# A change to a kernel

A Trainium2 kernel in raw Bass. Each change is traced through the code before it is run; then its result is given, and at the end why.

## The inputs

From the reference program:

~~~python
kernel_name = 'mk_prb_d2_jaxref_r8_5c1fb0'
~~~

The reference program's inputs, by name, type and shape:

~~~text
L0_attn_x: float32 [16, 256, 128]
L0_attn_q_w: float32 [128, 128]
L0_attn_q_b: float32 [128]
L0_attn_k_w: float32 [128, 128]
L0_attn_k_b: float32 [128]
L0_attn_v_w: float32 [128, 128]
L0_attn_v_b: float32 [128]
L0_attn_out_w: float32 [128, 128]
L0_attn_out_b: float32 [128]
L0_attn_proj: float32 [32, 8]
L0_attn_gamma: float32 [128]
L0_attn_beta: float32 [128]
L0_ffn_wqkv: float32 [2, 128, 1536]
L0_ffn_q_scale: float32 [2, 64]
L0_ffn_k_scale: float32 [2, 64]
L0_ffn_wo: float32 [2, 512, 128]
L0_ffn_ln_g: float32 [2, 128]
L0_ffn_ln_b: float32 [2, 128]
L0_ffn_w1: float32 [2, 128, 682]
L0_ffn_b1: float32 [2, 682]
L0_ffn_w2: float32 [2, 341, 128]
L0_ffn_b2: float32 [2, 128]
L1_attn_Wk: float32 [128, 128]
L1_attn_bk: float32 [128]
L1_attn_Wq: float32 [128, 128]
L1_attn_bq: float32 [128]
L1_attn_Wv: float32 [128, 128]
L1_attn_bv: float32 [128]
L1_attn_Wo: float32 [128, 128]
L1_attn_bo: float32 [128]
L1_ffn_Wr: float32 [128, 8]
L1_ffn_rb: float32 [8]
L1_ffn_W1: float32 [8, 128, 256]
L1_ffn_W2: float32 [8, 256, 128]
L1_ffn_W3: float32 [8, 128, 256]
L1_ffn_Ws1: float32 [128, 256]
L1_ffn_Ws2: float32 [256, 128]
L1_ffn_Ws3: float32 [128, 256]
~~~

## The kernel

This version passes the check below. Parts that the changes do not touch are left out, as marked.

~~~python
from contextlib import ExitStack
import numpy as np
import concourse.bass as bass
from concourse import mybir
ALU = mybir.AluOpType
ACT = mybir.ActivationFunctionType
AX = mybir.AxisListType
F32 = mybir.dt.float32
BF16 = mybir.dt.bfloat16
I32 = mybir.dt.int32
P = 128
BATCHES, SEQ, D = 16, 256, 128
G = 2
T = G * SEQ
TT = T // P
TURNS = BATCHES // G
FH, FD, FM = 16, 8, 32
LH, LD, WIN, DEPTH = 8, 64, 64, 2
INNER = LH * LD
# ... lines 20 to 22 left out
EX, EH = 8, 256
# ... lines 24 to 27 left out
COUNTS = {
    "xnT_ps": 1, "favor_qk_ps": 2, "favor_map_ps": 8, "favor_v_ps": 1, "favor_score_ps": 32,
    "favor_pv": 8, "favor_den": 2, "favor_out_ps": 1,
    "loc_raw_ps": 16, "loc_ss_ps": 4, "loc_sum_ps": 2, "loc_rT_ps": 2, "loc_rb_ps": 8, "loc_v_ps": 8,
# ... lines 32 to 38 stand in the diff
    "loc_sq": 16, "loc_ss": 2, "loc_rT": 2, "loc_v": 8, "loc_nmT": 4, "loc_p": 32,
    "glu_h": 4, "glu_sq": 2, "glu_gain": 1, "glu_gate": 6,
# ... lines 41 to 44 left out
    "loc_rec": 8, "loc_o": 8, "loc_x": 4, "loc_lo": 4, "glu_lo": 1,
    "glu_cen": 1, "glu_var": 2, "glu_rs": 2, "glu_hn": 1, "glu_gs": 3, "glu_as": 3, "glu_hid": 6, "glu_x": 1,
    "x1": 1, "xn2": 1, "att_v": 1, "att_rec": 2, "att_mx": 32, "att_nm": 1, "att_o": 2, "route_l": 1, "route_w": 1,
# ... lines 48 to 52 left out
LOADS = {
    "first": ("ident", "cols"),
# ... lines 55 to 61 stand in the diff
    f, b = np.float32, mybir.dt.np(BF16)
    p = np.arange(P)
    c = {}
    c["ident"] = np.eye(P, dtype=f)
    c["ident4"] = np.tile(np.eye(P), (1, 4)).astype(b)
    c["block8"] = ((p[:, None] % 32) // FD == p[None, :] // FM).astype(f)
    tri = (p[:, None] <= p[None, :]).astype(f)
    c["causal"] = np.concatenate([tri, np.ones((P, P), f), tri], 1)
# ... lines 70 to 73 left out
    c["winmask"] = np.concatenate([np.where(o, 0, NEG) for o in (ok0, ok1)] * G, 1).astype(b)
    kk, qq = p[:, None], np.arange(192)[None, :]
    band = np.where((qq >= kk) & (qq <= kk + WIN), 0, NEG)
    c["bandmask"] = np.concatenate([band, band[:, :P]], 1).astype(b)
    nr = np.zeros((P, 2, P))
    for g in range(2):
        nr[p % 32 // 2 == g, g] = 1
    c["nmrow"] = nr.astype(b)
    ss = np.zeros((P, 2, 32))
    for g in range(2):
        ss[p, g, 4 * g + p // 32] = 1
    c["sumrow"] = ss.astype(f)
    sc = np.zeros((P, 16))
# ... lines 87 to 89 left out
    c["sumcol"] = sc.astype(f)
    hs = np.zeros((16, 4, P))
# ... lines 92 to 94 left out
    c["headrow"] = np.tile(hs, (3, 1, 1)).astype(b)
    c["ones2"] = np.ones((2, AH * T // 2), b)
# ... lines 97 to 102 stand in the diff
    c["rank"] = np.tile(EX - np.arange(EX, dtype=f), (P, 1))
    half = np.arange(0, LD, 2, dtype=f)
    inv = (f(1) / f(10000.0) ** (half / f(LD))).astype(f)
    t = np.arange(SEQ, dtype=f)
    fr = (t[:, None] * inv[None]).astype(f)
    base = (half + f(0.4 * LD)) / f(1.4 * LD)
    sc = (base[None] ** ((t - SEQ // 2) / f(WIN // 2))[:, None]).astype(f)
    tabs = [np.cos(fr) * sc * f(8), np.sin(fr) * sc * f(8), np.cos(fr) / sc, np.sin(fr) / sc]
    c["rotary"] = np.stack([np.tile(x.T, (4, 1)) for x in tabs], 1).astype(f)
    return c
def build(nc, w, x, out):
    with ExitStack() as ctx:
        def sb(name, shape, dt=F32):
            return ctx.enter_context(nc.sbuf_tensor(name, shape, dt))
        bank = [ctx.enter_context(nc.psum_tensor(f"bank{i}", [P, 512], F32)) for i in range(8)]
        sem = {n: ctx.enter_context(nc.semaphore(n)) for n in COUNTS}
# ... lines 119 to 125 left out
        W = {}
# ... lines 127 to 138 left out
        w1s = W["w1"]
        b1s = sb("b1s", [P, DEPTH * 6])
# ... lines 141 to 146 stand in the diff
        mv = sb("mv", [P, TT, 2])
        st_in = sb("st_in", [P, TT, 6])
# ... lines 149 to 152 left out
        hT = sb("hT", [P, G, SEQ + 1])
# ... lines 154 to 160 left out
        ftm = sb("ftm", [P, TT, D])
        heads = sb("heads", [P, G, 2 * SEQ])
# ... lines 163 to 168 left out
        lv = sb("lv", [P, TT, INNER])
# ... lines 170 to 174 left out
        cen = sb("cen", [P, T])
        csq = lsq[:, 0, :]
# ... lines 177 to 196 left out
        xw = [cen[:], xB[:]]
# ... lines 198 to 203 left out
        rsm = sb("rsm", [P, 8, TT])
        silu = sb("silu", [P, 2, T])
# ... lines 206 to 219 stand in the diff
                   "loc_sT": "quad", "loc_wo": "quad", "loc_den": "norm", "final": "acc",
                   "route_T": "seven", "moe_g": "seven", "moe_w": "seven", "moe_u": "seven", "att_max": "seven",
                   "att_nmT": "seven", "favor_qk": "seven", "favor_v": "spare", "att_v": "acc", "att_sT": "five", "loc_pv": "norm", "loc_nmT": "rows", "favor_out": "norm"}
        turns_of = {n: 0 for n in RINGS}
# ... lines 224 to 230 stand in the diff
            last_in[i] = (freed_by, count, ahead, last_in[i] if i in last_in else None)
        def favor_jobs(*slot):
            if slot in FAVOR_AT:
                quad = FAVOR_AT[slot]
                if quad % 4 == 0:
                    job("favor_pv", quad // 4, "favor_att", quad // 4 + 1)
                for n in range(4 * quad, 4 * quad + 4):
# ... lines 238 to 243 left out
                job("moe_u", n, "moe_h", n + 1)
        for l in range(DEPTH):
# ... lines 246 to 256 stand in the diff
            favor_jobs(l, "sums")
            job("loc_rT", l, "loc_rT", l + 1)
# ... lines 259 to 262 left out
            for g in range(2):
                for i in range(4):
                    job("loc_max", 8 * l + 4 * g + i, "loc_mx", 8 * l + 4 * g + (i if g == 0 else (i + 1) % 4) + 1)
# ... lines 266 to 280 left out
            if l == 0:
                favor_jobs(l, "mean")
                job("glu_mean", l, "glu_cen", l + 1)
                job("glu_var", l, "glu_var", l + 1)
                favor_jobs(l, "var")
                job("glu_rb", l, "glu_hn", l + 1)
                favor_jobs(l, "gain")
# ... lines 288 to 290 left out
            else:
                job("glu_cen", 0, "glu_sq", 2)
                for c in range(3):
# ... lines 294 to 296 left out
                        job("glu_var", 1, "glu_var", 2)
                    if c == 1:
# ... lines 299 to 311 stand in the diff
            for pair in MAX_AT[q][part] if q in MAX_AT else ():
                for i in (2 * pair, 2 * pair + 1):
# ... lines 314 to 341 left out
        def bank_of(name, k=0):
            return bank[AT[name, k][0]]
        def counters(eng, it):
            def now(name, count):
                return COUNTS[name] * (it + 1) + count
            def prior(name, count=None):
                return COUNTS[name] * it + (COUNTS[name] if count is None else count)
            def freed(name, k=0):
                i, before, ahead = AT[name, k]
                by, count, turn, held = before if before else last_in[i]
                if turn and before and it + 1 == TURNS and not ahead:
                    by, count, turn, held = held
                turn += it - ahead - (0 if before else 1)
                return sem[by], max(COUNTS[by] * (turn + 1) + count, 1)
# ... lines 356 to 359 left out
        def _(sp):
            sp.dma_start(x_in[:], x[0]).then_inc(x_in_sem, 16)
            for group, names in LOADS.items():
                for n in names:
                    if n in ("wqkv0", "wqkv1"):
                        l = ("wqkv0", "wqkv1").index(n)
                        sp.dma_start(W["wqkv"][:, l, :], w["wqkv"][:, l, :]).then_inc(loaded[group], 16)
# ... lines 367 to 398 left out
            sp.wait_ge(stored, 16 * (TURNS + 1))
        @block.gpsimd
        def _(pool):
            nc.gpsimd.memset(hT[:], 0.0).then_inc(started, 1)
# ... lines 403 to 411 left out
            for it in range(TURNS):
                now, prior, freed = counters(pool, it)
                def rotate(l):
                    for p, (qk, g) in enumerate(PAIRS):
                        m, c = 4 * l + p, 4 * qk + 2 * g
                        pool.wait_ge(sem["loc_c"], now("loc_c", 2 * m + 2))
                        nc.gpsimd.tensor_tensor(lc[:, c, :], lc[:, c, :], lsb[2 * (m % 2)],
                                                ALU.subtract).then_inc(sem["loc_rot"], 1)
# ... lines 420 to 428 left out
                for q in range(1, EX + 1):
                    pool.wait_ge(sem["moe_w"], now("moe_w", q))
                    if q >= 3:
                        pool.wait_ge(sem["moe_u_ps"], now("moe_u_ps", 2 * q - 2))
                    nc.gpsimd.tensor_tensor(xw[q % 2], xn2T[:], wide_w[q % 2], ALU.mult).then_inc(sem["moe_xw"], 1)
                    if q == 1:
                        pool.wait_ge(sem["att_part2"], now("att_part2", 1))
                        nc.gpsimd.tensor_tensor(parts[:, :, 2, :], arest, parts[:, :, 1, :],
                                                ALU.subtract).then_inc(sem["att_part3"], 1)
        @block.tensor
        def _(pe):
            mm = nc.tensor.matmul
            I = W["ident"]
# ... lines 442 to 477 left out
            def early_value(it, j):
                now, prior, freed = counters(pe, it)
                pe.wait_ge(sem["hT"], now("hT", 2))
                pe.wait_ge(*freed("loc_v", j))
                b, t = divmod(j, 2)
                mm(bank_of("loc_v", j)[:], hT[:, b, t * P:(t + 1) * P],
                   W["wqkv"][:, 0, 2 * INNER:3 * INNER], start=True, stop=True).then_inc(sem["loc_v_ps"], 1)
# ... lines 485 to 492 left out
            def att_project(it, b):
                now, prior, freed = counters(pe, it)
                pe.wait_ge(sem["att_o"], now("att_o", b + 1))
# ... lines 496 to 510 left out
            pe.wait_ge(sem["loc_v"], COUNTS["loc_v"] + EARLY)
# ... lines 512 to 517 left out
            pe.wait_ge(*arrived("tables"))
            for it in range(TURNS):
# ... lines 520 to 531 left out
                def favor_score(quad):
# ... lines 533 to 536 left out
                    for k in range(4):
                        pe.wait_ge(*freed("favor_score", 4 * quad + k))
# ... lines 539 to 546 left out
                def favor_pv(quad):
# ... lines 548 to 552 left out
                    pe.wait_ge(sem["favor_p"], now("favor_p", 4 * quad + 4))
# ... lines 554 to 560 left out
                def favor_den(b):
                    pe.wait_ge(sem["favor_sums"], now("favor_sums", b + 1))
                    mm(bank_of("favor_pv", b)[:], W["den"][:], heads[:, b, :], start=True, stop=True).then_inc(
# ... lines 564 to 580 left out
                for l in range(DEPTH):
                    h = hT[:, :, 0:SEQ]
                    pe.wait_ge(sem["hT"], now("hT", 2 + l))
                    if l:
                        pe.wait_ge(sem["glu_lo"], now("glu_lo", 1))
                    if it == 0 and l == 0:
                        pe.wait_ge(sem["xnT"], now("xnT", 1))
                        pe.wait_ge(sem["favor_qk"], now("favor_qk", 2))
                        pe.wait_ge(sem["loc_v"], now("loc_v", EARLY))
                    def sums(g):
# ... lines 591 to 593 left out
                        for qk in range(2):
                            for ab in range(2):
                                r0 = 64 * qk + 32 * ab
# ... lines 597 to 602 stand in the diff
                            pe.wait_ge(*freed("loc_raw", n))
                            mm(bank_of("loc_raw", n)[:], W["wqkv"][:, l, c * P:(c + 1) * P], h,
                               start=True, stop=True).then_inc(sem["loc_raw_ps"], 1)
                        if l == 0 and p % 2 == 0:
                            favor_map(p // 2)
# ... lines 608 to 625 stand in the diff
                        last = mm(bank_of("loc_sum", l)[:, j * 16:j * 16 + 16], lsq[:, 0, j * P:(j + 1) * P],
                                  W["sumcol"][:], start=True, stop=True)
                    last.then_inc(sem["loc_sum_ps"], 1)
                    values(3)
                    favor_heads(l, "sums")
# ... lines 631 to 633 left out
                    for j in range(TT):
                        last = nc.tensor.transpose(o[:, j * P:(j + 1) * P],
                                                   lr3[:, j, :, :].rearrange("p a h -> p (a h)"),
                                                   W["ident4"][:, 0:P])
# ... lines 638 to 640 left out
                    for p in range(4):
                        pe.wait_ge(*freed("loc_rb", 4 * l + p))
                        o = bank_of("loc_rb", 4 * l + p)
                        mm(o[:], W["headrow"][:, p, :], lrT[:], start=True, stop=True).then_inc(sem["loc_rb_ps"], 1)
                        favor_heads(l, "rb", p)
                    for g in range(2):
                        k = 8 * l + 4 * g
                        for i in range(4):
                            pe.wait_ge(*freed("loc_max", k + i))
# ... lines 650 to 703 left out
                    def loc_pv(k):
# ... lines 705 to 714 left out
                        pe.wait_ge(*freed("loc_pv", k))
                        pe.wait_ge(sem["loc_v"], now("loc_v", TT * (l + 1)))
# ... lines 717 to 723 left out
                        last.then_inc(sem["loc_pv"], 1)
                    for n in range(5):
# ... lines 726 to 734 left out
                        if n >= 1:
                            loc_pv(k - 1)
                    if it == 0 and l == 0:
                        pe.wait_ge(*arrived("rest"))
                    for b in range(G):
# ... lines 740 to 746 left out
                    if l == 0:
                        favor_heads(l, "mean")
                        pe.wait_ge(*freed("glu_mean", l))
# ... lines 750 to 756 stand in the diff
                        for j in range(TT):
                            last = mm(o[:, j:j + 1], csq[:, j * P:(j + 1) * P], W["mean"][:, 0:1], start=True, stop=True)
                        last.then_inc(sem["glu_var_ps"], 1)
                        favor_heads(l, "var")
# ... lines 761 to 763 left out
                        for j in range(TT):
                            last = mm(o[:, j * P:(j + 1) * P], rs[:, j:j + 1].broadcast_to([P, P]), I[:],
                                      start=True, stop=True)
                        last.then_inc(sem["glu_rb_ps"], 1)
                        favor_heads(l, "gain")
                        pe.wait_ge(sem["glu_hn"], now("glu_hn", l + 1))
                        for c, (r0, m) in enumerate(HC):
                            pe.wait_ge(*freed("glu_g", 3 * l + c))
                            o = bank_of("glu_g", 3 * l + c)
                            mm(o[0:m, :], w1s[:, l, HID + r0:HID + r0 + m], cen[:], start=True, stop=True).then_inc(sem["glu_g_ps"], 1)
                            pe.wait_ge(*freed("glu_a", 3 * l + c))
                            o = bank_of("glu_a", 3 * l + c)
                            mm(o[0:m, :], w1s[:, l, r0:r0 + m], cen[:], start=True, stop=True).then_inc(sem["glu_a_ps"], 1)
                    else:
                        pe.wait_ge(*freed("glu_cen"))
                        for b in range(G):
                            pe.wait_ge(sem["glu_h"], now("glu_h", 3 + b))
                            pe.wait_ge(sem["loc_lo"], now("loc_lo", 3 + b))
# ... lines 782 to 784 left out
                        for c, (r0, m) in enumerate(HC):
# ... lines 786 to 791 left out
                            if c == 0:
                                pe.wait_ge(*freed("glu_var", 1))
                                o = bank_of("glu_var", 1)
                                pe.wait_ge(sem["glu_sq"], now("glu_sq", 2))
# ... lines 796 to 813 left out
                    else:
                        for j in range(TT):
                            mm(o[:, j * P:(j + 1) * P], xB[:, j * P:(j + 1) * P], I[:], start=(j == 0), stop=False,
                               skip_group_check=True)
                        pe.wait_ge(sem["favor_done"], now("favor_done", 1))
                        for j in range(TT):
                            mm(o[:, j * P:(j + 1) * P], I[:], x1[:, j, :], start=False, stop=False, skip_group_check=True)
# ... lines 821 to 825 left out
                    last.then_inc(sem["glu_out_ps"], 1)
                    if l == 0:
# ... lines 828 to 834 stand in the diff
                transpose4(o, ftm, "xn2T_ps")
                pe.wait_ge(sem["xn2T"], now("xn2T", 1))
# ... lines 837 to 841 left out
                last.then_inc(sem["route_ps"], 1)
# ... lines 843 to 848 left out
                for j in range(TT):
                    last = mm(o[:, j * P:(j + 1) * P], xn2T[:, j * P:(j + 1) * P], W["aw"][:, 2, :],
# ... lines 851 to 857 stand in the diff
                        pe.wait_ge(*freed("moe_g", n))
                        mm(bank_of("moe_g", n)[:], W["mw3"][:, ORDER[q], i * P:(i + 1) * P], xn2T[:],
                           start=True, stop=True).then_inc(sem["moe_g_ps"], 1)
                def expert_weight(q):
                    pe.wait_ge(*freed("moe_w", q))
                    pe.wait_ge(sem["route_T"], now("route_T", 1))
                    mm(bank_of("moe_w", q)[:], W["pick"][:, ORDER[q]:ORDER[q] + 1].broadcast_to([3 * EX, P]), wT,
                       start=True, stop=True).then_inc(sem["moe_w_ps"], 1)
                def expert_unit(q):
                    if q:
                        pe.wait_ge(sem["moe_xw"], now("moe_xw", q))
                    for i in range(2):
                        n = 2 * q + i
                        pe.wait_ge(*freed("moe_u", n))
                        mm(bank_of("moe_u", n)[:], W["mw1"][:, ORDER[q], i * P:(i + 1) * P], xw[q % 2] if q else xn2T[:],
                           start=True, stop=True).then_inc(sem["moe_u_ps"], 1)
                def expert_out(q):
# ... lines 875 to 882 left out
                    last.then_inc(sem["moe_out_ps"], 1)
# ... lines 884 to 954 left out
                def att_pv(quad):
                    b, i = divmod(quad, 4)
                    if i == 0:
                        pe.wait_ge(*freed("att_pv", b))
                        pe.wait_ge(sem["att_v"], now("att_v", 1))
                    o = bank_of("att_pv", b)
                    pe.wait_ge(sem["att_p"], now("att_p", 4 * quad + 4))
                    side = i // 2 * SEQ
                    for kt in range(2):
                        for j in range(4):
                            last = mm(o[32 * j:32 * j + 32, side:side + SEQ], avz[:, 2 * b + kt, 4 * i + j, :],
                                      apr[(4 * quad + j) % 8][:, kt * SEQ:(kt + 1) * SEQ],
                                      start=(i == 0 and kt == 0), stop=(i == 3 and kt == 1), skip_group_check=True)
# ... lines 968 to 975 stand in the diff
                    if pair >= 2 and pair % 2 == 1:
                        att_pv((pair - 3) // 2)
                    if pair == 12:
                        att_den(0)
                att_project(it, 0)
# ... lines 981 to 987 stand in the diff
            A = nc.scalar.activation
            for n in reversed(COUNTS):
# ... lines 990 to 992 left out
            def shifted(src, name, k):
                A(hT[0:64, :, 0:SEQ], src[0:64, :].rearrange("p (b t) -> p b t", b=G), ACT.Copy).then_inc(sem[name], 1)
                A(hT[64:P, :, 1:SEQ + 1], src[64:P, :].rearrange("p (b t) -> p b t", b=G), ACT.Copy).then_inc(sem[name], 1)
            def turn_input(it):
                now, prior, freed = counters(act, it)
                act.wait_ge(sem["xnT_ps"], now("xnT_ps", 1))
                shifted(bank_of("xnT"), "hT", 0)
                A(xnT[:], bank_of("xnT")[:], ACT.Copy).then_inc(sem["xnT"], 1)
            def early_value(it, j):
                now, prior, freed = counters(act, it)
                act.wait_ge(sem["loc_v_ps"], now("loc_v_ps", j + 1))
                A(lv[:, j, :], bank_of("loc_v", j)[:], ACT.Copy).then_inc(sem["loc_v"], 1)
# ... lines 1005 to 1010 left out
            def queries(it):
# ... lines 1012 to 1017 left out
                for i in range(2):
                    act.wait_ge(sem["favor_qk"], now("favor_qk", i + 1))
                    A(fsq[:, i, :], fqk[:, i, :], ACT.Square).then_inc(sem["favor_sq"], 1)
            turn_input(0)
            for j in range(EARLY):
                early_value(0, j)
            act.wait_ge(prep, 1)
            queries(0)
            act.wait_ge(prep, 13)
# ... lines 1027 to 1038 stand in the diff
                            for i in range(c - 1, c + 3):
                                act.wait_ge(sem["favor_map_ps"], now("favor_map_ps", i + 1))
                                A(phi[:, i, :], bank_of("favor_map", i)[:], ACT.Exp, bias=phibias[:, 0:1]).then_inc(
# ... lines 1042 to 1053 stand in the diff
                        spread_values("favor_v")
                    act.wait_ge(sem["loc_rT_ps"], now("loc_rT_ps", l + 1))
                    A(lrT[:], bank_of("loc_rT", l)[0:48, 0:256].bitcast(BF16), ACT.Copy).then_inc(sem["loc_rT"], 1)
# ... lines 1057 to 1059 left out
                    A(heads[:, l, :], bank_of("favor_pv", l)[:], ACT.Copy).then_inc(sem["favor_sums"], 1)
                    for k in range(16 * l, 16 * l + 16):
                        if k % 8 == 0:
                            g = k // 8 % 2
                            act.wait_ge(sem["loc_nmT_ps"], now("loc_nmT_ps", 2 * l + g + 1))
                            A(lnmT[:, g, :], bank_of("loc_nmT", 2 * l + g)[:, 0:256].bitcast(BF16), ACT.Copy).then_inc(
                                sem["loc_nmT"], 1)
                        act.wait_ge(sem["loc_sT_ps"], now("loc_sT_ps", k + 1))
                        if k >= 8:
                            act.wait_ge(sem["loc_pv"], now("loc_pv", k // 4 - 1))
                        A(lp[k % 8], bank_of("loc_sT", k)[:, 0:LSPAN], ACT.Exp).then_inc(sem["loc_p"], 1)
                    A(warm[:], W["ident"][:, 0:1], ACT.Gelu)
                    for b in range(G):
                        t = slice(b * SEQ, (b + 1) * SEQ)
# ... lines 1074 to 1081 stand in the diff
                            if n >= 2:
                                act.wait_ge(sem["glu_hid"], now("glu_hid", n - 1))
                            A(gate[0:m, n % 2, :], bank_of("glu_g", n)[0:m, :], ACT.Gelu,
                                    bias=b1s[0:m, 6 * l + 2 * c + 1:6 * l + 2 * c + 2]).then_inc(sem["glu_gate"], 1)
                    else:
                        act.wait_ge(sem["glu_cen_ps"], now("glu_cen_ps", 1))
                        A(csq, bank_of("glu_cen")[:], ACT.Square).then_inc(sem["glu_sq"], 1)
                        act.wait_ge(sem["glu_rb_ps"], now("glu_rb_ps", 2))
                        A(cen[:], bank_of("glu_rb", 1)[:], ACT.Copy).then_inc(sem["glu_gain"], 1)
# ... lines 1091 to 1095 left out
                    if l == 0:
                        act.wait_ge(sem["glu_x"], now("glu_x", 1))
                        A(hT[64:P, :, 1:SEQ + 1], xB[64:P, :].rearrange("p (b t) -> p b t", b=G), ACT.Copy).then_inc(
                            sem["hT"], 1)
                if it + 1 < TURNS:
                    turn_input(it + 1)
                if it + 1 < TURNS:
# ... lines 1103 to 1108 stand in the diff
                    act.wait_ge(sem["att_qk_ps"], now("att_qk_ps", i + 1))
                    A(aqk[:, i, :], bank_of("att_qk", i)[:], ACT.Identity, bias=apb[:, i:i + 1],
# ... lines 1111 to 1115 left out
                A(parts[:, :, 0, :], aqk, ACT.Copy).then_inc(sem["att_part1"], 1)
                A(warm[:], W["ident"][:, 0:1], ACT.Silu)
                def gates(q):
                    for n in (2 * q, 2 * q + 1):
                        act.wait_ge(sem["moe_g_ps"], now("moe_g_ps", n + 1))
# ... lines 1121 to 1123 left out
                def widen(q):
                    act.wait_ge(sem["moe_w_ps"], now("moe_w_ps", q))
                    if q >= 3:
                        act.wait_ge(sem["moe_xw"], now("moe_xw", q - 2))
# ... lines 1128 to 1134 stand in the diff
                act.wait_ge(sem["favor_pv"], now("favor_pv", 8))
                spread_values("att_v")
                widen(1)
                act.wait_ge(sem["att_rest"], now("att_rest", 1))
                A(parts[:, :, 1, :], arest, ACT.Copy).then_inc(sem["att_part2"], 1)
                gates(1)
                for q in range(2, EX + 1):
                    widen(q)
                    gates(q)
                    if q == EX:
                        act.wait_ge(sem["att_nmT_ps"], now("att_nmT_ps", 1))
                        act.wait_ge(sem["nm_out"], prior("nm_out"))
                        A(anmT[:], bank_of("att_nmT")[0:2 * AH, 0:256].bitcast(BF16), ACT.Copy).then_inc(sem["att_nmT"], 1)
                A(warm[:], W["ident"][:, 0:1], ACT.Exp)
                if it + 1 < TURNS:
                    queries(it + 1)
                for k in range(G * AH):
                    act.wait_ge(sem["att_sT_ps"], now("att_sT_ps", k + 1))
                    if k >= 8:
                        act.wait_ge(sem["att_pv"], now("att_pv", k // 4 - 1))
                    A(apr[k % 8], bank_of("att_sT", k)[:], ACT.Exp).then_inc(sem["att_p"], 1)
                    if k == 21:
                        act.wait_ge(sem["att_pv"], now("att_pv", 4))
                        act.wait_ge(sem["favor_out_ps"], now("favor_out_ps", 1))
                        A(heads[:, 0, :], bank_of("att_pv", 0)[:], ACT.Copy).then_inc(sem["att_sums"], 1)
                act.wait_ge(sem["att_pv"], now("att_pv", 8))
                A(heads[:, 1, :], bank_of("att_pv", 1)[:], ACT.Copy).then_inc(sem["att_sums"], 1)
        @block.vector
        def _(dve):
# ... lines 1164 to 1167 left out
            def link(ins):
                step[0] += 1
                ins.then_inc(sem["vec_step"], 1)
                dve.wait_ge(sem["vec_step"], COUNTS["vec_step"] + step[0])
# ... lines 1172 to 1235 left out
            def tables(l):
# ... lines 1237 to 1267 left out
            dve.wait_ge(*arrived("tables"))
            for it in range(TURNS):
# ... lines 1270 to 1272 left out
                def favor_out(b):
                    share = ftm[:].rearrange("p t d -> p (t d)")
                    dve.wait_ge(sem["favor_den"], now("favor_den", b + 1))
                    link(V.reciprocal(share, bank_of("favor_pv", b)[:]))
                    V.tensor_tensor(heads[:, b, :], heads[:, b, :], share, ALU.mult).then_inc(sem["favor_att"], 1)
                def favor_heads(*slot):
                    if slot in FAVOR_AT:
                        quad = FAVOR_AT[slot]
                        if quad >= 2:
                            dve.wait_ge(sem["favor_pv"], now("favor_pv", quad - 1))
# ... lines 1283 to 1286 left out
                for l in range(DEPTH):
                    if it == 0 and l == 1:
                        dve.wait_ge(*arrived("rest"))
                    for p, (qk, g) in enumerate(PAIRS):
# ... lines 1291 to 1296 left out
                        if p == 0:
                            if l:
                                dve.wait_ge(sem["loc_sT_ps"], now("loc_sT_ps", 16))
                            else:
                                dve.wait_ge(sem["att_pv"], prior("att_pv"))
# ... lines 1302 to 1321 left out
                    V.tensor_tensor(lr3[:, :, 2, :], rest, lr3[:, :, 1, :], ALU.subtract).then_inc(sem["loc_rs"], 1)
# ... lines 1323 to 1331 left out
                    for g in range(2):
# ... lines 1333 to 1335 left out
                            V.tensor_reduce(lmx[:, :, i, g], bank_of("loc_max", 8 * l + h)[:].rearrange("p (j k) -> p j k", j=TT),
                                            AX.X, ALU.max).then_inc(sem["loc_mx"], 1)
# ... lines 1338 to 1341 left out
                        V.scalar_tensor_tensor(lo, mx, -1.0, hi, ALU.mult, ALU.subtract).then_inc(sem["loc_nm"], 1)
                    favor_out(l)
                    for n in range(4):
# ... lines 1345 to 1347 left out
                        V.reciprocal(lrec[:, k % 2, :], bank_of("loc_den", k)[:, 0:SEQ]).then_inc(sem["loc_rec"], 1)
                        dve.wait_ge(sem["loc_rec"], now("loc_rec", k + 1))
                        dve.wait_ge(sem["loc_pv"], now("loc_pv", k + 1))
# ... lines 1351 to 1354 left out
                        if k == 5:
# ... lines 1356 to 1361 left out
                            if it + 1 < TURNS:
                                input_scale(it + 1)
                    for b in range(G):
# ... lines 1365 to 1368 left out
                        dve.wait_ge(sem["loc_x"], now("loc_x", n + 1))
                        V.tensor_copy(hT[0:64, b, 0:SEQ], xB[0:64, t]).then_inc(sem["loc_lo"], 1)
# ... lines 1371 to 1382 stand in the diff
                        link(V.tensor_scalar(ra[:, TT:2 * TT], mv[:, :, 1], 1e-6, None, ALU.add))
                        for j in range(TT):
                            ins = V.scalar_tensor_tensor(res[:, j, :], res[:, j, :], mv[:, j, 0:1], W["rows"][:, 2, :],
                                                         ALU.subtract, ALU.mult)
# ... lines 1387 to 1390 left out
                    rsqrt(2 * TT if l or it + 1 < TURNS else TT).then_inc(sem["glu_rs"], 1)
                    if l == 0 and it + 1 < TURNS:
                        dve.wait_ge(sem["glu_rs"], now("glu_rs", 1))
                        input_root()
                    favor_heads(l, "var")
# ... lines 1396 to 1402 left out
                    if l == 0:
                        dve.wait_ge(sem["glu_rb_ps"], now("glu_rb_ps", l + 1))
                        V.tensor_tensor(cen[:], cen[:], bank_of("glu_rb", l)[:], ALU.mult).then_inc(sem["glu_hn"], 1)
# ... lines 1406 to 1441 left out
                    if l == 0:
# ... lines 1443 to 1445 left out
                        V.tensor_copy(hT[0:64, :, 0:SEQ], xB[0:64, :].rearrange("p (b t) -> p b t", b=G)).then_inc(
                            sem["glu_lo"], 1)
                norm(bank_of("glu_out", 1)[:].rearrange("p (t d) -> p t d", t=TT), ftm, 1e-5).then_inc(sem["xn2"], 1)
                dve.wait_ge(sem["route_ps"], now("route_ps", 1))
                R = [route[:, i, :].rearrange("p (t e) -> p t e", t=TT) for i in range(10)]
                wide = lambda a: a.unsqueeze(2).broadcast_to([P, TT, EX])
# ... lines 1452 to 1470 left out
                V.tensor_tensor(rsm[:, 3, :], rsm[:, 7, :], rsm[:, 0, :], ALU.subtract).then_inc(sem["route_d"], 1)
# ... lines 1472 to 1484 left out
                V.tensor_tensor(wf3[:, :, 2, :], rest, wf3[:, :, 1, :], ALU.subtract).then_inc(sem["route_w"], 1)
                dve.wait_ge(sem["att_part1"], now("att_part1", 1))
                V.tensor_tensor(arest, aqk, parts[:, :, 0, :], ALU.subtract).then_inc(sem["att_rest"], 1)
                def expert_hidden(q):
                    for n in (2 * q, 2 * q + 1):
                        dve.wait_ge(sem["moe_u_ps"], now("moe_u_ps", n + 1))
                        dve.wait_ge(sem["moe_silu"], now("moe_silu", n + 1))
                        if q >= 2:
                            dve.wait_ge(sem["moe_out_ps"], now("moe_out_ps", q - 1))
# ... lines 1494 to 1513 left out
                V.scalar_tensor_tensor(anm[:, :, 1, :], amx[:], -1.0, anm[:, :, 0, :], ALU.mult,
                                       ALU.subtract).then_inc(sem["att_nm"], 1)
                expert_hidden(EX)
                for b in range(G):
                    share = ftm[:].rearrange("p t d -> p (t d)")
# ... lines 1519 to 1527 stand in the diff
def kernel(**inputs):
# ... lines 1529 to 1533 left out
    def spread(v):
        return np.broadcast_to(v, (P,) + v.shape)
# ... lines 1536 to 1540 left out
    def sides(m):
        n = m.shape[1]
        o = np.zeros((2, 4, 2, 16, n), np.float32)
# ... lines 1544 to 1562 left out
    wqkv = g("L0_ffn_wqkv").transpose(1, 0, 2)
# ... lines 1564 to 1599 left out
~~~

## The check

Each version is built for the chip and then run in the instruction-level simulator with its race detector on. The run must end, and the outputs must be finite and agree with the reference within bounds. A version can fail by a data race, a semaphore race, a deadlock, NaN or inf, wrong values, a read of memory that it has not written, or a refusal by the build. The simulator fills memory that was never written with NaN and refuses most reads of bytes that still belong to an earlier tile.

## Change 1, to the kernel above

~~~diff
--- before.py
+++ after.py
@@ -32,7 +32,7 @@
     "loc_max_ps": 16, "loc_nmT_ps": 4, "loc_sT_ps": 32, "loc_den": 8, "loc_pv": 8, "loc_wo_ps": 4,
     "glu_mean_ps": 1, "glu_cen_ps": 1, "glu_var_ps": 2, "glu_rb_ps": 2, "glu_a_ps": 6, "glu_g_ps": 6, "glu_out_ps": 2,
     "xn2T_ps": 1, "att_qk_ps": 2, "att_v_ps": 1, "att_max_ps": 32, "att_nmT_ps": 1, "att_sT_ps": 32,
-    "att_pv": 8, "att_den": 2, "route_ps": 1, "moe_g_ps": 18, "moe_u_ps": 18, "moe_out_ps": 9,
+    "att_pv": 8, "att_den": 2, "att_rows_ps": 1, "route_ps": 1, "moe_g_ps": 18, "moe_u_ps": 18, "moe_out_ps": 9,
     "route_T_ps": 1, "moe_w_ps": 8,
     "final_ps": 1,
     "x_kept": 1, "xnT": 1, "hT": 3, "favor_qk": 2, "favor_sq": 2, "favor_phi": 8, "favor_sums": 2, "att_sums": 2,
@@ -55,7 +55,7 @@
     "gated": ("w1", "b1", "center"),
     "favor": ("fw", "aw", "block8", "projT"),
     "local": ("rotary", "wqkv0", "rows"),
-    "tables": ("sumrow", "causal", "sumcol", "ident4", "headrow", "winmask", "nmrow", "bandmask", "den", "mean"),
+    "tables": ("sumrow", "causal", "sumcol", "ident4", "headrow", "winmask", "nmrow", "bandmask", "den", "den8", "mean"),
     "rest": ("wo", "w2", "wqkv1", "wr", "rb", "pick", "rank", "mw3", "mw1", "mw2"),
 }
 def consts():
@@ -97,6 +97,9 @@
     den = np.zeros((P, P))
     den[p // 16 * 16 + 8, p] = 1
     c["den"] = den.astype(f)
+    den8 = np.zeros((P, 8))
+    den8[np.arange(8) * 16 + 8, np.arange(8)] = 1
+    c["den8"] = den8.astype(f)
     c["mean"] = np.full((P, P), 1.0 / D, f)
     c["center"] = (np.eye(P) - 1.0 / D).astype(f)
     c["pick"] = (np.arange(3 * EX)[:, None] % EX == np.arange(EX)[None, :]).astype(b)
@@ -141,6 +144,7 @@
         apb = sb("apb", [P, 2])
         phibias = sb("phibias", [P, 1])
         warm = sb("warm", [P, 1])
+        quot = sb("quot", [P, 32])
         x_in = sb("x_in", [P, TT, D])
         x1 = sb("x1", [P, TT, D])
         st = sb("st", [P, TT, 6])
@@ -206,14 +210,14 @@
         sq4 = [lsq[:, 0, :], lsq[:, 1, :], silu[:, 0, :], silu[:, 1, :]]
         dnm = nc.dram_tensor("dnm", [2, AH, T], BF16, kind="Internal").ap()
         block = ctx.enter_context(nc.Block())
-        EARLY = 2
+        EARLY = 3
         FAVOR_AT = {(0, "raws"): 0, (0, "sums"): 1, (0, "rb", 0): 2, (0, "rb", 2): 3,
-                    (0, "mean"): 4, (0, "var"): 5, (0, "gain"): 6, (1, "raws"): 7}
+                    (0, "mean"): 4, (0, "var"): 5, (0, "gain"): 6, (1, "sums"): 7}
         FAVOR_PV = {(0, "sums"): 0, (0, "rb", 0): 1, (0, "rb", 2): 2, (0, "nmT"): 3,
-                    (0, "var"): 4, (0, "gain"): 5, (0, "out"): 6, (1, "sums"): 7}
+                    (0, "var"): 4, (0, "gain"): 5, (0, "out"): 6, (1, "nmT"): 7}
         ORDER = [EX] + list(range(EX))
-        MAX_AT = {3: ((), (0,), (1, 2)), 4: ((3,), (4,), (5,)), 5: ((6,), (7,), (8,)),
-                  6: ((9,), (10,), (11,)), 7: ((12,), (13,), (14, 15))}
+        MAX_AT = {3: ((), (), (0, 1)), 4: ((2,), (3,), (4, 5)), 5: ((6,), (7,), (8,)),
+                  6: ((9,), (10,), (11, 12)), 7: ((13,), (14,), (15,))}
         RINGS = {"short": range(0, 6), "long": range(6, 8), "quad": range(0, 4), "norm": range(4, 8), "rows": [3, 7, 3, 6], "wide": [4, 5, 6, 0], "wide1": [4, 5, 7, 0],
                  "five": range(0, 5), "seven": [0, 1, 2, 3, 4, 7, 5], "acc": [6], "tail": [7, 5], "spare": [7], "late": [5]}
         RING_OF = {"favor_pv": "long", "att_pv": "tail", "loc_ss": "long",
@@ -224,7 +228,7 @@
         LONG = [("glu_var", 1), ("glu_rb", 1)]
         last_in, first_in, AT = {}, {}, {}
         def job(name, k, freed_by, count, ahead=0):
-            ring = "late" if (name, k, ahead) == ("loc_v", 1, 1) else ("quad", "wide", "quad", "wide1")[k // 4] if name == "loc_max" else "long" if (name, k) in LONG else RING_OF[name] if name in RING_OF else "short"
+            ring = "late" if (name, k, ahead) == ("loc_v", 2, 1) else ("quad", "wide", "quad", "wide1")[k // 4] if name == "loc_max" else "long" if (name, k) in LONG else RING_OF[name] if name in RING_OF else "short"
             i = RINGS[ring][turns_of[ring] % len(RINGS[ring])]
             turns_of[ring] += 1
             AT[name, k] = (i, last_in[i] if i in last_in else None, ahead)
@@ -246,11 +250,13 @@
             job("loc_ss", l, "loc_ss", l + 1)
             for c in range(8):
                 job("loc_raw", 8 * l + c, "loc_sq", 8 * l + c + 1)
+                if l == 1 and c == 5:
+                    job("loc_v", TT, "loc_v", TT + 1)
                 if l == 0 and c % 4 == 1:
                     for i in range(c - 1, c + 3):
                         job("favor_map", i, "favor_phi", i + 1)
             favor_jobs(l, "raws")
-            for j in range(0 if l else EARLY, TT - 1):
+            for j in range(1 if l else EARLY, TT - 1):
                 job("loc_v", TT * l + j, "loc_v", TT * l + j + 1)
             job("loc_sum", l, "loc_sum", l + 1)
             job("loc_v", TT * l + TT - 1, "loc_v", TT * l + TT)
@@ -299,13 +305,14 @@
                         job("glu_rb", 1, "glu_gain", 1)
             job("glu_out", l, "x1" if l else "glu_x", 1)
         job("xnT", 0, "xnT", 1, ahead=1)
-        job("loc_v", 0, "loc_v", 1, ahead=1)
+        for j in range(2):
+            job("loc_v", j, "loc_v", j + 1, ahead=1)
         job("xn2T", 0, "xn2T", 1)
         job("route", 0, "route_l", 1)
         for i in range(2):
             job("att_qk", i, "att_qk", i + 1)
         job("att_v", 0, "att_v", 1)
-        job("loc_v", 1, "loc_v", 2, ahead=1)
+        job("loc_v", 2, "loc_v", 3, ahead=1)
         def weight_job(q):
             job("moe_w", q, "moe_w", q)
         def max_jobs(q, part):
@@ -597,6 +604,11 @@
                                 last = mm(bank_of("loc_ss", l)[r0:r0 + 32, :], W["sumrow"][:, g, :], sq4[2 * qk + ab],
                                           start=(g == 0), stop=(g == 1), skip_group_check=True)
                         last.then_inc(sem["loc_ss_ps"], 1)
+                    def values(j):
+                        pe.wait_ge(*freed("loc_v", TT * l + j))
+                        b, t = divmod(j, 2)
+                        mm(bank_of("loc_v", TT * l + j)[:], hT[:, b, t * P:(t + 1) * P],
+                           W["wqkv"][:, l, 2 * INNER:3 * INNER], start=True, stop=True).then_inc(sem["loc_v_ps"], 1)
                     for p, (qk, g) in enumerate(PAIRS):
                         for ab in range(2):
                             n, c = 8 * l + 2 * p + ab, 4 * qk + 2 * g + ab
@@ -608,18 +620,15 @@
                         if it and l == 0 and p == 0:
                             att_project(it - 1, 1)
                         if p == 2:
+                            if l:
+                                values(0)
                             sums(0)
-                    def values(j):
-                        pe.wait_ge(*freed("loc_v", TT * l + j))
-                        b, t = divmod(j, 2)
-                        mm(bank_of("loc_v", TT * l + j)[:], hT[:, b, t * P:(t + 1) * P],
-                           W["wqkv"][:, l, 2 * INNER:3 * INNER], start=True, stop=True).then_inc(sem["loc_v_ps"], 1)
                     if l:
-                        values(0)
                         values(1)
                     favor_heads(l, "raws")
                     sums(1)
-                    values(2)
+                    if l:
+                        values(2)
                     pe.wait_ge(*freed("loc_sum", l))
                     pe.wait_ge(sem["loc_ss"], now("loc_ss", l + 1))
                     for j in range(TT):
@@ -750,7 +759,7 @@
                         o = bank_of("glu_mean", l)
                         pe.wait_ge(sem["glu_h"], now("glu_h", 2))
                         pe.wait_ge(sem["loc_lo"], now("loc_lo", 2))
-                        mm(o[:], W["mean"][:], h, start=True, stop=True).then_inc(sem["glu_mean_ps"], 1)
+                        mm(o[:], W["center"][:], h, start=True, stop=True).then_inc(sem["glu_mean_ps"], 1)
                         pe.wait_ge(*freed("glu_var", l))
                         o = bank_of("glu_var", l)
                         pe.wait_ge(sem["glu_sq"], now("glu_sq", l + 1))
@@ -828,7 +837,8 @@
                         favor_heads(l, "out")
                 if it + 1 < TURNS:
                     turn_input(it + 1)
-                    early_value(it + 1, 0)
+                    for j in range(2):
+                        early_value(it + 1, j)
                 pe.wait_ge(*freed("xn2T"))
                 o = bank_of("xn2T")
                 pe.wait_ge(sem["xn2"], now("xn2", 1))
@@ -851,7 +861,7 @@
                               start=True, stop=True)
                 last.then_inc(sem["att_v_ps"], 1)
                 if it + 1 < TURNS:
-                    early_value(it + 1, 1)
+                    early_value(it + 1, 2)
                 def expert_gate(q):
                     for i in range(2):
                         n = 2 * q + i
@@ -968,8 +978,19 @@
                     last.then_inc(sem["att_pv"], 1)
                 def att_den(b):
                     pe.wait_ge(sem["att_sums"], now("att_sums", b + 1))
-                    mm(bank_of("att_pv", b)[:], W["den"][:], heads[:, b, :], start=True, stop=True).then_inc(
-                        sem["att_den"], 1)
+                    if b == 0:
+                        mm(bank_of("att_pv", b)[:], W["den"][:], heads[:, b, :], start=True, stop=True).then_inc(
+                            sem["att_den"], 1)
+                    else:
+                        for i in range(4):
+                            last = mm(bank_of("att_pv", b)[:, 8 * i:8 * i + 8], heads[:, b, i * P:(i + 1) * P], W["den8"][:],
+                                      start=True, stop=True)
+                        last.then_inc(sem["att_den"], 1)
+                def att_rows():
+                    pe.wait_ge(sem["att_rec"], now("att_rec", 2))
+                    for i in range(4):
+                        last = mm(bank_of("att_pv", 1)[:, i * P:(i + 1) * P], ftm[:, i, :], I[:], start=True, stop=True)
+                    last.then_inc(sem["att_rows_ps"], 1)
                 for pair in range(G * AH // 2 + 2):
                     if pair < G * AH // 2:
                         att_sT(pair)
@@ -981,7 +1002,8 @@
                 att_den(1)
                 if it + 1 < TURNS:
                     favor_values(it + 1)
-                else:
+                att_rows()
+                if it + 1 == TURNS:
                     att_project(it, 1)
         @block.scalar
         def _(act):
@@ -1027,12 +1049,20 @@
             for it in range(TURNS):
                 now, prior, freed = counters(act, it)
                 for l in range(DEPTH):
+                    def local_value(j):
+                        n = TT * l + j
+                        act.wait_ge(sem["loc_v_ps"], now("loc_v_ps", n + 1))
+                        if l:
+                            act.wait_ge(sem["loc_pv"], now("loc_pv", 4))
+                        A(lv[:, j, :], bank_of("loc_v", n)[:], ACT.Copy).then_inc(sem["loc_v"], 1)
                     for c in range(8):
                         n = 8 * l + c
                         act.wait_ge(sem["loc_c"], now("loc_c", n + 1))
                         if c >= 4:
                             act.wait_ge(sem["loc_ss_ps"], now("loc_ss_ps", 2 * l + 1))
                         A(sq4[c % 4], bank_of("loc_raw", n)[:], ACT.Square).then_inc(sem["loc_sq"], 1)
+                        if l == 1 and c == 5:
+                            local_value(0)
                         if l == 0 and c % 4 == 1:
                             if c == 1:
                                 act.wait_ge(sem["att_pv"], prior("att_pv"))
@@ -1042,12 +1072,8 @@
                                     sem["favor_phi"], 1)
                     act.wait_ge(sem["loc_ss_ps"], now("loc_ss_ps", 2 * l + 2))
                     A(lsq[:, 0, :], bank_of("loc_ss", l)[:], ACT.Copy).then_inc(sem["loc_ss"], 1)
-                    for j in range(0 if l else EARLY, TT):
-                        n = TT * l + j
-                        act.wait_ge(sem["loc_v_ps"], now("loc_v_ps", n + 1))
-                        if l:
-                            act.wait_ge(sem["loc_pv"], now("loc_pv", 4))
-                        A(lv[:, j, :], bank_of("loc_v", n)[:], ACT.Copy).then_inc(sem["loc_v"], 1)
+                    for j in range(1 if l else EARLY, TT):
+                        local_value(j)
                     if l == 0:
                         act.wait_ge(sem["favor_v_ps"], now("favor_v_ps", 1))
                         act.wait_ge(sem["att_pv"], prior("att_pv"))
@@ -1074,8 +1100,8 @@
                         act.wait_ge(sem["loc_x"], now("loc_x", 2 * l + b + 1))
                         A(hT[64:P, b, 1:SEQ + 1], xB[64:P, t], ACT.Copy).then_inc(sem["glu_h"], 1)
                     if l == 0:
-                        act.wait_ge(sem["glu_cen"], now("glu_cen", l + 1))
-                        A(csq, cen[:], ACT.Square).then_inc(sem["glu_sq"], 1)
+                        act.wait_ge(sem["glu_mean_ps"], now("glu_mean_ps", 1))
+                        A(csq, bank_of("glu_mean", l)[:], ACT.Square).then_inc(sem["glu_sq"], 1)
                         for c, (r0, m) in enumerate(HC):
                             n = 3 * l + c
                             act.wait_ge(sem["glu_g_ps"], now("glu_g_ps", n + 1))
@@ -1103,6 +1129,8 @@
                     early_value(it + 1, 0)
                 act.wait_ge(sem["xn2"], now("xn2", 1))
                 A(x1[:].rearrange("p t d -> p (t d)"), bank_of("glu_out", 1)[:], ACT.Copy).then_inc(sem["x1"], 1)
+                if it + 1 < TURNS:
+                    early_value(it + 1, 1)
                 act.wait_ge(sem["xn2T_ps"], now("xn2T_ps", 1))
                 A(xn2T[:], bank_of("xn2T")[:], ACT.Copy).then_inc(sem["xn2T"], 1)
                 for i in range(2):
@@ -1128,7 +1156,7 @@
                     A(wide_w[q % 2], bank_of("moe_w", q)[:], ACT.Copy).then_inc(sem["moe_w"], 1)
                 gates(0)
                 if it + 1 < TURNS:
-                    early_value(it + 1, 1)
+                    early_value(it + 1, 2)
                 act.wait_ge(sem["route_T_ps"], now("route_T_ps", 1))
                 A(wT, bank_of("route_T")[0:3 * EX, 0:256].bitcast(BF16), ACT.Copy).then_inc(sem["route_T"], 1)
                 act.wait_ge(sem["att_v_ps"], now("att_v_ps", 1))
@@ -1371,12 +1399,8 @@
                     if l == 0 and it + 1 < TURNS:
                         input_moments(it + 1)
                     if l == 0:
-                        dve.wait_ge(sem["glu_mean_ps"], now("glu_mean_ps", l + 1))
-                        dve.wait_ge(sem["glu_h"], now("glu_h", 2))
-                        dve.wait_ge(sem["loc_lo"], now("loc_lo", 2))
-                        V.tensor_tensor(cen[:].rearrange("p (b t) -> p b t", b=G), hT[:, :, 0:SEQ],
-                                              bank_of("glu_mean", l)[:].rearrange("p (b t) -> p b t", b=G),
-                                              ALU.subtract).then_inc(sem["glu_cen"], 1)
+                        dve.wait_ge(sem["glu_sq"], now("glu_sq", 1))
+                        V.tensor_copy(cen[:], bank_of("glu_mean", l)[:]).then_inc(sem["glu_cen"], 1)
                     favor_heads(l, "mean")
                     if l:
                         moments(res)
@@ -1519,9 +1543,16 @@
                     dve.wait_ge(sem["att_den"], now("att_den", b + 1))
                     if b:
                         dve.wait_ge(sem["att_o"], now("att_o", 1))
-                    V.reciprocal(share, bank_of("att_pv", b)[:]).then_inc(sem["att_rec"], 1)
-                    dve.wait_ge(sem["att_rec"], now("att_rec", b + 1))
-                    V.tensor_tensor(heads[:, b, :], heads[:, b, :], share, ALU.mult).then_inc(sem["att_o"], 1)
+                    if b == 0:
+                        V.reciprocal(share, bank_of("att_pv", b)[:]).then_inc(sem["att_rec"], 1)
+                        dve.wait_ge(sem["att_rec"], now("att_rec", 1))
+                        V.tensor_tensor(heads[:, b, :], heads[:, b, :], share, ALU.mult).then_inc(sem["att_o"], 1)
+                    else:
+                        link(V.reciprocal(quot[:], bank_of("att_pv", b)[:, 0:32]))
+                        V.tensor_copy(share.rearrange("p (h r) -> p h r", r=16),
+                                      quot[:].unsqueeze(2).broadcast_to([P, 32, 16])).then_inc(sem["att_rec"], 1)
+                        dve.wait_ge(sem["att_rows_ps"], now("att_rows_ps", 1))
+                        V.tensor_tensor(heads[:, b, :], heads[:, b, :], bank_of("att_pv", b)[:], ALU.mult).then_inc(sem["att_o"], 1)
                 if it + 1 == TURNS:
                     turn_output(it)
 _WEIGHTS = None
~~~

### Trace

1. The diff in order.
   - COUNTS gains `att_rows_ps`: 1.
   - `den8` [128,8] is added to the tables, and `quot` [128,32] to SBUF.
   - `EARLY` goes from 2 to 3. Favor quad 7 scores move to (1,"sums") and its PV to (1,"nmT"). `MAX_AT` is reshuffled.
   - The "late" bank 5 now serves `loc_v` 2. Job `loc_v` TT follows raw c=5. Two ahead jobs, `loc_v` 0 and 1, follow `xnT`.
   - PE: `values(0)` of layer 1 moves to p==2, and `values(2)` runs only in layer 1. `W["center"]` replaces `W["mean"]`. Early values are 0,1 and later 2.
   - `att_den(1)` is transposed, and `att_rows` writes bank `att_pv` 1.
   - ACT: `local_value` and the early copies are moved, and `csq` comes from PSUM.
   - DVE: `glu_cen` is a copy, and the b=1 attention quotient uses `quot`, `ftm` and PSUM.

2. `MAX_AT`. The pairs listed are 0,1 / 2,3,4,5 / 6,7,8 / 9,10,11,12 / 13,14,15. All 16 appear once, in order. Both the job table and its users key on this table where printed.

3. Is the job order still PE's order for `loc_v`?
   - Layer 0: `range(3,3)` is empty, then `loc_sum`, then `loc_v` 3. PE runs the sums, then `values(3)`.
   - Layer 1: raws 0..5, `loc_v` 4, raws 6,7, `loc_v` 5,6, `loc_sum`, `loc_v` 7. PE at p==2 has issued c=4,5, then calls `values(0)`; afterwards 1, 2, sum, 3. They match.

4. Can `values(0)` deadlock against `if c >= 4: act.wait_ge(sem["loc_ss_ps"], ...)`? `values(0)` stands before `sums(0)`. RING_OF is fully printed and `loc_raw` and `loc_v` fall to "short", six banks. The sixth job back is raw c=0, freed by `loc_sq` 9, which does not need `sums(0)`. `values(1)` takes raw c=3's bank, freed by `loc_sq` 12, also before the c=4 gate. ACT's `local_value(0)` after c=5 waits for `loc_v_ps` 5, already issued. Its `loc_pv` 4 is layer 0's. No cycle.

5. Short-ring positions after the shift.
   - Layer 0 uses indices 0 to 60 as printed: 16 raws and maps, quad scores, sum, v3, rT, rb, `glu_mean` at 43, `glu_var` 44, `glu_rb` 49, `glu_out` 60. The `glu_g` and `glu_a` jobs are taken as six per layer.
   - Layer 1 ends with `glu_out` at 90. Then `xnT` 91, v0 92, v1 93, xn2T 94, route 95, qk0 96, qk1 97.
   - Banks: `xnT` 1, v0 2, v1 3, xn2T 4, route 5, qk0 0, qk1 1. The late v2 takes bank 5 behind route.

6. `freed` steps back only one `held` record on the last turn. Could an ahead job sit on an ahead job? The predecessor of v2 is route, and those of `xnT`, v0 and v1 are layer-1 jobs. One step suffices. In the prologue `freed` passes at once, so banks must differ: 1, 2, 3, 5 do. The later `now("loc_v", EARLY)` covers all three copies.

7. Is `lv` free for early values 1 and 2? ACT waits `loc_v_ps`. PE issued them after layer 1's `loc_pv`, and the Trainium skill's TensorE page says matmuls complete in program order. PE reads the `lv` slots only under `loc_v` counts. Closed.

8. Favor quad 7. Layer 0 already places quad 3's PV at "nmT" before `favor_sums` of that layer, and nmT 1 reuses `favor_pv` 0's bank 7. Layer 1 mirrors it: nmT 3 reuses `favor_pv` 1's bank 6. The layer guards of some call sites are left out. The job side calls `favor_jobs(l, "sums")` for both layers, as PE does.

9. `glu_mean`: `center` is symmetric, I − 1/D, so the product is h minus its mean. ACT squares the bank after `glu_mean_ps`, and DVE copies after `glu_sq`, so the two never share the bank. Does the DVE read of `cen` in `glu_hn` still have an ordering, now that `glu_sq` precedes `glu_cen`? `glu_mean` at index 43 and `glu_rb` at 49 are one ring turn apart, on bank 1. PE's `glu_rb` therefore waits for the mean bank's release (its job line is printed unchanged only for `glu_cen`, `l + 1`). `glu_rb_ps` follows the copy. Closed.

10. Attention b=1 values. The matmul gives out[token, c] = heads[16c+8, token] for block i at columns 8i..8i+7. Each is `start=True` on its own columns with nothing accumulating, so cleared bits do no harm. All 32 columns on 128 partitions are written before `quot` reads them. The copy sets `ftm[:, i, 16c+r]`. Against the identity, PE yields out[16c+r, token], the reciprocal of what `den` gave. The multiply has one PSUM input, which VectorE may take.

11. Orders there. `link` completes the reciprocal before the copy, hence before `att_rec` 2 and PE's overwrite. `ftm` is rewritten only after `att_o` 1, and its next DVE write follows the `att_rows_ps` wait. `vec_step` uses a running `step[0]`, so one more link per turn needs no constant. On the last turn `att_rows` precedes `att_project(it, 1)`, so no cycle.

12. Who may take bank 5 after `att_pv` 1? In the next turn raws 0,1 use banks 0,1 and favor maps 0..3 use 2..5, issued before `att_project(it-1, 1)` waits for `att_o`. The bank's job line is left out. If it releases on `att_rec`, map 3 could write while DVE multiplies from the bank; if on `att_o`, as `favor_pv` does with `favor_att`, it is ordered. The printed lines do not decide it.

13. Weighing. Values, bank rotation, counts and deadlock paths close. The riskiest new access is the DVE multiply reading `bank_of("att_pv", 1)` after `att_rows_ps`. Its producer side is closed by that wait, while its release side rests on the unprinted job line. A pass is the forecast, with a race in bank 5 as the main alternative.

Verdict before the run: it passes the check (chance of passing: 60 in 100).

### Result

The version passed the check. It also gave the right result on a Trainium2 chip.

## Why change 1 passed

A near version read memory that it had not written, or went out of bounds:

~~~text
RuntimeError: Attempt to read data for sbuf tensor w_den8 (id: 17) accessed memory that's uninitialized
~~~

From that version to this one:

~~~diff
--- before.py
+++ after.py
@@ -56,5 +56,5 @@
     "favor": ("fw", "aw", "block8", "projT"),
     "local": ("rotary", "wqkv0", "rows"),
-    "tables": ("sumrow", "causal", "sumcol", "ident4", "headrow", "winmask", "nmrow", "bandmask", "den", "mean"),
+    "tables": ("sumrow", "causal", "sumcol", "ident4", "headrow", "winmask", "nmrow", "bandmask", "den", "den8", "mean"),
     "rest": ("wo", "w2", "wqkv1", "wr", "rb", "pick", "rank", "mw3", "mw1", "mw2"),
 }
~~~

The easiest break is the new constant `den8`. `consts()` builds it and `att_den(1)` reads it as the moving operand `W["den8"][:]`, but its SBUF bytes come only from the sync engine's loop `for group, names in LOADS.items(): for n in names`. The entry `"den8"` in `LOADS["tables"]` puts it in that loop. PE passes `pe.wait_ge(*arrived("tables"))` before its turn loop, so the load is ordered before the last-batch denominator matmuls; the body of `arrived` is left out.

The near version differs only in that name. It still had the tensor, and its run stopped on a read of `w_den8`: "accessed memory that's uninitialized". An array in `consts()` and a slot in SBUF do not fill the bytes. This rule comes from the code and the message: a constant that has no other load must be named in `LOADS` before an engine reads it. (`ones2` is built in `consts()` and is not named there; the printed lines do not show how it is used.)

With the bytes present the arithmetic holds. Row 16c+8 selects column c, four matmuls fill the 32 columns that `quot` reads, and the 16-fold copy of their reciprocals followed by the identity matmul gives on every partition the reciprocal of the denominator that `den` gave. `link`, `att_rec`, `att_rows_ps` and `att_o` order the steps. This version gave the right result on the chip; the near version on a chip: not run.

The trace in hindsight. The forecast was right. Step 10 came nearest to deciding it: it follows the 32 denominator columns through `quot`, `ftm` and the identity. It never asks who writes `w_den8`, however; step 1 records only that "`den8` [128,8] is added to the tables". The line that the near run tests was therefore listed but not used as a reason. Step 12 left open who releases bank 5 after `att_pv` 1, because that job line is left out; the check reported no race there, though the pass does not print the line. Step 5 took `glu_g` and `glu_a` as six per layer, and step 8 relied on call sites partly left out.

To carry over. When a change adds a constant that a matmul reads and that has no other load, check that its name is in the load list of a group the reading engine waits for before the first read, not only that the host array exists.
